# A change to a kernel

A Trainium2 kernel in raw Bass. Each change is traced through the code before it is run; then its result is given, and at the end why.

## The inputs

From the reference program:

~~~python
kernel_name = 'mk_prb_d1_jaxref_r4_e2b38f'
~~~

The reference program's inputs, by name, type and shape:

~~~text
L0_attn_hidden_states: float32 [2, 4096, 512]
L0_attn_Wq: float32 [512, 512]
L0_attn_Wk: float32 [512, 512]
L0_attn_Wv: float32 [512, 512]
L0_attn_Wb: float32 [512, 16]
L0_attn_o_norm_weight: float32 [32]
L0_attn_Wo: float32 [512, 512]
L0_ffn_gate_w: float32 [512, 1536]
L0_ffn_up_w: float32 [512, 1536]
L0_ffn_down_w: float32 [1536, 512]
L0_ffn_gate_scale: float32 [1536]
L0_ffn_up_scale: float32 [1536]
L0_ffn_down_scale: float32 [512]
~~~

## The kernel

This version passes the check below. Parts that the changes do not touch are left out, as marked.

~~~python
import concourse.bass as bass
from concourse import mybir
from contextlib import ExitStack
BATCH, LENGTH, DM = 2, 4096, 512
HEADS, DH = 16, 32
INNER = 1536
P = 128
SPAN_B = 256
SPANS = LENGTH // SPAN_B
TOK = BATCH * SPAN_B
TILES = TOK // P
CHUNK = 32
STEPS = SPAN_B // CHUNK
BC = BATCH * STEPS
QUADS = P // DH
MS = HEADS // QUADS
# ... lines 17 to 37 stand in the diff
SQUARE_ORDER = (5, 6, 7, 0, 1, 2, 3, 4)
# ... lines 39 to 41 left out
def bank_of(job):
    return job % 4 if job < JOB_DN + 3 else JOB_DN % 4
# ... lines 44 to 52 left out
def delta_block_kernel(nc: bass.Bass, x: bass.AP, wq: bass.AP, wk: bass.AP, wv: bass.AP, wb: bass.AP,
                       onw: bass.AP, wo: bass.AP, gate_w: bass.AP, up_w: bass.AP, down_w: bass.AP,
                       gate_s: bass.AP, up_s: bass.AP, down_s: bass.AP, out: bass.AP):
    F32, F16, BF16, I32 = mybir.dt.float32, mybir.dt.float16, mybir.dt.bfloat16, mybir.dt.int32
# ... lines 57 to 59 left out
    x_v = x.rearrange("b (i h p) d -> b i p h d", h=2, p=P)
    out_v = out.rearrange("b (i h p) d -> b i p h d", h=2, p=P)
    ctx = ExitStack()
    with ctx:
        def sb(name, shape, dt=F32):
            return ctx.enter_context(nc.sbuf_tensor(name, shape, dt))
        def sem(name):
            return ctx.enter_context(nc.semaphore(name))
        w_hi = sb("w_hi", [P, KT_, 3 * DM + P], F16)
        w_lo = sb("w_lo", [P, KT_, 3 * DM], F16)
        wo_hi = sb("wo_hi", [P, MS, DM], F16)
        wo_lo = sb("wo_lo", [P, MS, DM], F16)
        wgu = sb("wgu", [P, KT_, 2 * INNER], F16)
        wd = sb("wd", [P, IC, DM], BF16)
        xs = sb("xs", [P, 2, TILES, DM])
        xt_hi = sb("xt_hi", [P, KT_, TOK], F16)
        xt_lo = sb("xt_lo", [P, KT_, TOK], F16)
        f_hi = sb("f_hi", [P, IC, TOK], F16)
        f_lo = sb("f_lo", [P, IC, TOK], F16)
        sg = sb("sg", [P, 2, TOK])
        fuse = sb("fuse", [P, FUSE_RING, TOK])
        kpv = sb("kpv", [P, 3, MS * BC * DH])
        qt = sb("qt", [P, MS * BC, DH])
        kq = sb("kq", [P, MS * BC, 2, CHUNK])
        at = sb("at", [P, 2048])
        mt = sb("mt", [P, 2048])
# ... lines 86 to 90 left out
        beta = sb("beta", [P, MS * BC])
        ssk, ssq, sso = (sb(n, [P, MS * BC]) for n in ("ssk", "ssq", "sso"))
        rk, ro, newton = (sb(n, [P, MS * BC]) for n in ("rk", "ro", "newton"))
        q_scale = sb("q_scale", [P, 1])
        k_least = sb("k_least", [P, 1])
        beta_t = sb("beta_t", [P, 2, CHUNK])
        stats = sb("stats", [P, TILES, 6])
        mv = sb("mv", [P, TILES, 2])
        var_e = sb("var_e", [P, TILES])
        rstd = sb("rstd", [P, TILES])
# ... lines 101 to 103 left out
        neg_half = sb("neg_half", [P, MS * BC])
# ... lines 105 to 121 left out
        D = [ctx.enter_context(nc.psum_tensor(f"D{b}", [P, 512], F32)) for b in range(4)]
        T_all = ctx.enter_context(nc.psum_tensor("T", [P, 4, 512], F32))
        T = [T_all[:, b, :] for b in range(4)]
        chain_banks = lambda c: T_all[:, 2 * (c % 2):2 * (c % 2) + 2, 0:MS * 96].rearrange("p b (m a t) -> p b m a t", m=MS, a=3)
        pt, kt, vt = (kpv[:, i, :].rearrange("p (n d) -> p n d", d=DH) for i in range(3))
        grams = T_all[:, :, :].rearrange("p g (n a t) -> p (g n) a t", n=8, a=2)
# ... lines 128 to 138 stand in the diff
        ot_v = qt[:, :, :].rearrange("p (m b c) t -> p b c m t", m=MS, b=BATCH)
        f_f32 = f_hi[:, :, :].rearrange("p a b -> p (a b)").bitcast(F32)
        raw = [kq_flat[:, 0:INNER], kq_flat[:, INNER:2 * INNER], f_f32[:, 0:INNER], f_f32[:, INNER:2 * INNER]]
        f_f32 = f_lo[:, :, :].rearrange("p a b -> p (a b)").bitcast(F32)
        magic = [at[:, 0:INNER], mt[:, 0:INNER], f_f32[:, 0:INNER], f_f32[:, INNER:2 * INNER]]
# ... lines 144 to 150 stand in the diff
        v_rounded, p_rounded, wd_ready = sem("v_rounded"), sem("p_rounded"), sem("wd_ready")
        consts = sem("consts")
        amax_ready, amax_summed, scales_ready = sem("amax_ready"), sem("amax_summed"), sem("scales_ready")
# ... lines 154 to 158 left out
        var_ready, rstd_ready, xn_ready = sem("var_ready"), sem("rstd_ready"), sem("xn_ready")
        xt_hi_ready, xt_lo_ready = sem("xt_hi_ready"), sem("xt_lo_ready")
# ... lines 161 to 165 left out
        m_ready, zero_ready, diag_ready, beta_ready = sem("m_ready"), sem("zero_ready"), sem("diag_ready"), sem("beta_ready")
        tt_ready, p_ready = sem("tt_ready"), sem("p_ready")
        u_ready, w_ready, r_ready, s_ready = sem("u_ready"), sem("w_ready"), sem("r_ready"), sem("s_ready")
        ws_read, ds_read = sem("ws_read"), sem("ds_read")
        sg_ready, f_ready, fhi_ready, flo_ready = sem("sg_ready"), sem("f_ready"), sem("fhi_ready"), sem("flo_ready")
        dn_ready, acc_ready, wo_added = sem("dn_ready"), sem("acc_ready"), sem("wo_added")
# ... lines 172 to 179 stand in the diff
            if n < GU_PIECES:
# ... lines 181 to 187 left out
        def _(sp):
            def load_piece(n):
                if n < GU_PIECES:
                    src, dst = (gate_w, up_w)[n % 2][(n // 2) * P:(n // 2 + 1) * P, :], raw[slot(n)]
                else:
                    r = 3 * (n - GU_PIECES) * P
# ... lines 194 to 200 stand in the diff
                sp.dma_start(dst[:, :, :].rearrange("p n d -> p (n d)").rearrange("p (k c) -> p k c", k=KT_),
                             src.rearrange("(k p) c -> p k c", p=P)).then_inc(w_loaded[n], 16)
            sp.dma_start(wb_raw[:, :, :], wb.rearrange("(k p) c -> p k c", p=P)).then_inc(w_loaded[3], 16)
# ... lines 204 to 212 left out
            for i in range(2, PIECES - V_PIECES):
                sp.wait_ge(p_rounded, i - 1)
                load_piece(V_PIECES + i)
# ... lines 216 to 245 stand in the diff
                for h in range(QUADS):
                    s = slice(32 * h, 32 * h + 32)
                    last = nc.tensor.matmul(out[s], lhs[s], rhs[s], start=start, stop=True, skip_group_check=shared)
                return last
            def transpose_xn(j, bank):
# ... lines 251 to 266 stand in the diff
                pe.wait_ge(xn_ready, j + 1)
                if j == 3:
                    pe.wait_ge(xt_lo_ready, 1)
                transpose_xn(j, b)
            for i, n in enumerate(SQUARE_ORDER):
                pe.wait_ge(sq_ready, i + 1)
                for c in range(IC):
                    last = nc.tensor.matmul(T[0][:, 12 * n + c:12 * n + c + 1], squares[i % 2][:, c * P:(c + 1) * P], ones[:, :],
                                            start=True, stop=True)
# ... lines 276 to 285 stand in the diff
                            if job:
                                pe.wait_ge(dn_ready, since(TILES))
                        elif job == JOB_DN + 3:
                            pe.wait_ge(dn_ready, since(TILES, 1))
                        elif before in JOB_K:
                            pe.wait_ge(k_sq, since(MS, JOB_K.index(before) + 1))
                        elif before in JOB_Q:
                            pe.wait_ge(q_sq, since(MS, JOB_Q.index(before) + 1))
                        elif before == JOB_B:
# ... lines 295 to 318 stand in the diff
                        c = side * INNER + ic * P
# ... lines 320 to 337 left out
                    pe.wait_ge(xt_lo_ready, since(TILES, TILES))
                    for job in range(5):
                        project(job)
# ... lines 341 to 361 stand in the diff
                    pe.wait_ge(kt_ready, since(MS, MS))
                    pe.wait_ge(vk_ready, since(1, 1))
                    for g in range(8):
# ... lines 365 to 369 left out
                            pe.wait_ge(u_ready, since(8, g - 3))
# ... lines 371 to 378 stand in the diff
                            pe.wait_ge(flo_ready, since(IC, 3 * part + 3))
                            pe.wait_ge(wd_ready, 1)
                        for ic in range(3 * part, 3 * part + 3):
                            nc.tensor.matmul(D[bank][:, :], f_hi[:, ic, j * P:(j + 1) * P], wd[:, ic, :], start=ic == 0, stop=False)
                            last = nc.tensor.matmul(D[bank][:, :], f_lo[:, ic, j * P:(j + 1) * P], wd[:, ic, :],
                                                    start=False, stop=ic == IC - 1)
                        if part == 3:
# ... lines 386 to 392 stand in the diff
                            pe.wait_ge(w_ready, since(8, 8))
# ... lines 394 to 409 left out
                        for b in range(BATCH):
                            for m in range(MS):
                                pc = m * BC + b * STEPS + c
                                last = quads(T[2 * (c % 2) + b][:, 96 * m + 32:96 * m + 96], vt[:, pc, :],
# ... lines 414 to 422 stand in the diff
                project_out(j, j, last=True)
        @block.scalar
        def _(act):
# ... lines 426 to 438 left out
            for i, n in enumerate(SQUARE_ORDER):
# ... lines 440 to 445 left out
                nc.scalar.activation(squares[i % 2], wgu[:, n // 2, (n % 2) * INNER:(n % 2 + 1) * INNER],
# ... lines 447 to 456 stand in the diff
                    nc.scalar.activation(mt[:, :], o_wide, ACT.Square, scale=q_scale[:, :]).then_inc(o_sq, 1)
                    def evacuate_k(m):
                        full(("job", JOB_K[m]))
                        bank = bank_of(JOB_K[m])
                        nc.scalar.activation(kq[:, m * BC:(m + 1) * BC, 0, :], D[bank][:, :].rearrange("p (n t) -> p n t", t=CHUNK),
                                             ACT.Copy).then_inc(kwide_ready, 1)
                        if m == 2:
                            act.wait_ge(acc_ready, since(TILES))
                        nc.scalar.activation(k_sqs[m], D[bank][:, :], ACT.Square).then_inc(k_sq, 1)
                    def evacuate_q(m):
                        full(("job", JOB_Q[m]))
                        bank = bank_of(JOB_Q[m])
                        nc.scalar.activation(kq[:, m * BC:(m + 1) * BC, 1, :], D[bank][:, :].rearrange("p (n t) -> p n t", t=CHUNK),
                                             ACT.Copy).then_inc(qwide_ready, 1)
                        nc.scalar.activation(flat(pt)[:, m * TOK:(m + 1) * TOK], D[bank][:, :],
# ... lines 472 to 484 stand in the diff
                    for m in range(MS):
                        act.wait_ge(v_raw, since(MS, m + 1))
                        v_group = flat(vt)[:, m * TOK:(m + 1) * TOK]
# ... lines 488 to 495 stand in the diff
                        if ic >= 2:
                            act.wait_ge(f_ready, since(IC, ic - 1))
# ... lines 498 to 501 left out
                    def copy_u(g):
                        act.wait_ge(w_ready, since(8, g + 1))
                        nc.scalar.activation(vt[:, 8 * g:8 * g + 8, :],
                                             T[g % 4][:, :].rearrange("p (n a d) -> p n a d", n=8, a=2)[:, :, 1, :],
                                             ACT.Copy).then_inc(u_ready, 1)
# ... lines 507 to 513 stand in the diff
                        ins.then_inc(wd_ready, 1)
# ... lines 515 to 517 left out
                    for c in range(STEPS):
                        if c in XT_AT:
                            full(("xt", XT_AT[c]))
# ... lines 521 to 536 stand in the diff
            pool.wait_ge(consts, 1)
# ... lines 538 to 567 left out
            def inverse_root(x, y, step, after_last):
                for n in range(NEWTONS):
# ... lines 570 to 577 left out
                    last = nc.gpsimd.tensor_tensor(y, y, newton[:, :], ALU.mult)
# ... lines 579 to 591 stand in the diff
                        steps[0] += 1
# ... lines 593 to 618 stand in the diff
                return nc.vector.bn_stats(stats[:, j, :], xs[:, par, j, :])
            def layer_norm_apply(j, par):
                return nc.vector.tensor_scalar(xn[:, j, :], xs[:, par, j, :], mv[:, j, 0:1], rstd[:, j:j + 1],
                                               ALU.subtract, ALU.mult)
            def low_xt(j, bank):
                nc.vector.tensor_tensor(xt_lo[:, :, j * P:(j + 1) * P], D[bank][:, :].rearrange("p (k n) -> p k n", k=KT_),
                                        xt_hi[:, :, j * P:(j + 1) * P], ALU.subtract).then_inc(xt_lo_ready, 1)
            done = [0]
            def one(ins):
# ... lines 628 to 634 stand in the diff
                one(nc.vector.bn_aggr(mv[:, j, :], stats[:, j, :]))
            nc.vector.tensor_scalar(var_e[:, :], mv[:, :, 1], LN_EPS, None, ALU.add).then_inc(var_ready, 1)
# ... lines 637 to 709 left out
            def gate_up_scale():
# ... lines 711 to 714 left out
                one(nc.vector.tensor_scalar(row_inv[:, :].bitcast(I32), b_a[:, :].bitcast(I32), float(14 << 23), None, ALU.subtract))
# ... lines 716 to 734 stand in the diff
                        steps[0] += 1
                        return steps[0]
                    def after(n):
                        dve.wait_ge(v_step, since(V_STEPS, n))
                    def full(job):
                        dve.wait_ge(dense_done, since(DENSE, XT_FIRST + DONE["job", job] + 1))
                        return bank_of(job)
# ... lines 742 to 753 left out
                    def b_to_tokens():
                        bank = full(JOB_B)
                        nc.vector.transpose(bt[:, :, :].rearrange("p c q -> p (c q)"), D[bank][:, :]).then_inc(b_raw, 1)
                        dve.wait_ge(b_raw, since(1, 1))
                        nc.vector.tensor_tensor(tb[:, :, :], bt[:, :, 0:MS].rearrange("p c m -> p m c"),
                                                bt[:, :, MS:2 * MS].rearrange("p c m -> p m c"), ALU.add).then_inc(b_summed, 1)
                    def beta_over_k(s):
                        half = slice(32 * s, 32 * s + 32)
                        after(steps[0])
                        step(nc.vector.tensor_scalar(ssk[:, half], ssk[:, half], k_least[:, :], None, ALU.max))
                        dve.wait_ge(tb_ready, since(1, 1))
                        step(nc.vector.tensor_scalar(beta[:, half], tb[:, :, :].rearrange("p m c -> p (m c)")[:, half], 0.5, 0.5,
                                                     ALU.mult, ALU.add))
                        after(steps[0])
                        step(nc.vector.reciprocal(rk[:, half], ssk[:, half]))
                        after(steps[0])
# ... lines 770 to 777 stand in the diff
                                                     apply_transpose=True))
                    q_summed = [0, 0]
                    diagonal = lambda s: t_flat[:, 1024 * s:1024 * (s + 1):CHUNK + 1]
                    def read_grams(s):
                        problems = slice(32 * s, 32 * s + 32)
                        dve.wait_ge(tiled_done, since(TILED, 4 * s + 4))
                        dve.wait_ge(on_ready, since(1, 1))
                        nc.vector.transpose(m_prob[:, s], grams[:, :, 0, :].rearrange("p n j -> p j n")).then_inc(m_ready, 1)
# ... lines 786 to 826 stand in the diff
                        nc.vector.tensor_tensor(f_lo[:, ic, :], fuse[:, ic % FUSE_RING, :], f_hi[:, ic, :],
                                                ALU.subtract).then_inc(flo_ready, 1)
                    def fuse_tile(ic):
                        bank = full(gate_up_job(2 * ic + 1))
                        dve.wait_ge(sg_ready, since(IC, ic + 1))
                        if ic:
                            low_part(ic - 1)
                        dve.wait_ge(flo_ready, since(IC, max(0, ic + 1 - FUSE_RING)))
                        nc.vector.scalar_tensor_tensor(fuse[:, ic % FUSE_RING, :], D[bank][:, :], usf[:, ic:ic + 1], sg[:, ic % 2, :],
                                                       ALU.mult, ALU.mult).then_inc(f_ready, 1)
# ... lines 837 to 845 left out
                    def products(j):
                        rows, cols = CHUNK - 1 - j, j + 1
# ... lines 848 to 862 stand in the diff
                        nc.vector.tensor_tensor(vt[:, :, :], vt[:, :, :], per_token(rk), ALU.mult).then_inc(vk_ready, 1)
                    for op in range(2 * (CHUNK - 1)):
# ... lines 865 to 872 left out
                        if op in FUSE_AT:
# ... lines 874 to 890 stand in the diff
                            dve.wait_ge(flo_ready, since(IC, IC))
                        dve.wait_ge(acc_ready, since(TILES, max(0, j - 1)))
                        nc.vector.tensor_tensor(fuse[:, j % 2, :], D[bank][:, :], ds_row[:, :], ALU.mult).then_inc(dn_ready, 1)
                    for c in range(STEPS):
# ... lines 895 to 898 left out
                            dve.wait_ge(u_ready, since(8, 8))
# ... lines 900 to 917 stand in the diff
                        nc.vector.tensor_tensor(state[:, :, :, :], state[:, :, :, :], blocks(outer_p), ALU.add).then_inc(s_ready, 1)
# ... lines 919 to 931 stand in the diff
                count[0] += 1
                return count[0]
            def after(n):
                dve.wait_ge(v_step, V_STEPS * SPANS + n)
# ... lines 936 to 947 left out
            for m in range(MS):
                after(step(nc.vector.transpose(pt[:, m * BC:(m + 1) * BC, :], per_token(ro)[:, m * BC:(m + 1) * BC, :])))
                nc.vector.scalar_tensor_tensor(o_wide[:, groups[m]], o_wide[:, groups[m]], q_scale[:, :], flat(pt)[:, groups[m]],
# ... lines 951 to 957 stand in the diff
                y = xs[:, 1, j, :]
                nc.vector.scalar_tensor_tensor(y, D[j][:, :], w_inv[:, 4:5], y, ALU.mult, ALU.add).then_inc(wo_added, 1)
# ... lines 960 to 977 left out
~~~

## The check

Each version is built for the chip and then run in the instruction-level simulator with its race detector on. The run must end, and the outputs must be finite and agree with the reference within bounds. A version can fail by a data race, a semaphore race, a deadlock, NaN or inf, wrong values, a read of memory that it has not written, or a refusal by the build. The simulator fills memory that was never written with NaN and refuses most reads of bytes that still belong to an earlier tile.

## Change 1, to the kernel above

~~~diff
--- before.py
+++ after.py
@@ -17,21 +17,23 @@
 KT_ = DM // P
 IC = INNER // P
 LN_EPS = O_EPS = 1e-05
-JOB_K, JOB_B, JOB_Q, JOB_V, JOB_WO, JOB_GU, JOB_DN = (0, 3, 5, 7), 2, (1, 4, 6, 8), (9, 10, 11, 12), 13, 17, 41
+TURNS = 4
+JOB_K, JOB_B, JOB_Q, JOB_V, JOB_WO, JOB_GU, JOB_DN = (0, 2, 4, 7), 5, (1, 3, 6, 8), (9, 10, 11, 12), (13, 14, 39, 40), 15, 41
 PROJECTIONS = 13
 XT_BANKS = [0, 2, 3, 0]
 NEXT_XT_BANK = 0
 DENSE, XT_FIRST = 49, 4
-XT_AT = {2: 0, 3: 1, 4: 2, 5: 3}
+XT_AT = {2: 0, 3: 1, 5: 2, 6: 3}
 TILED = 32
 DONE_UW, DONE_CHAIN = 8, 16
 V_STEPS, P_STEPS = 92, 23
 FUSE_RING = 4
 SQUARE_SLOT = (2, 3, 0, 1)
-V_AT = {0: 0, 4: 1, 9: 2, 13: 3}
-OUT_AT = {17: 0, 20: 1, 22: 2, 25: 3}
-VK_AT = 23
-FUSE_AT = {27: 0, 31: 1, 34: 2, 37: 3, 40: 4, 43: 5, 46: 6, 50: 7, 54: 8, 60: 9}
+V_AT = {0: 0, 2: 1, 7: 2, 12: 3}
+OUT_AT = {16: 0, 18: 1}
+VK_AT = 18
+FUSE_AT = {20: 0, 24: 1, 27: 2, 30: 3, 33: 4, 36: 5, 39: 6, 42: 7, 45: 8, 49: 9, 53: 10, 58: 11}
+STATS_AT, AGGREGATE_AT, APPLY_AT = {2: 1}, {0: 0, 3: 1}, {1: 0, 4: 1}
 NEWTONS = 3
 GU_PIECES, PIECES = 2 * KT_, 2 * KT_ + 4
 V_PIECES = 5
@@ -128,11 +130,14 @@
         t_flat = at[:, :]
         t_prob = t_flat.rearrange("p (g i c) -> p g i c", g=2, i=CHUNK)
         m_prob = mt[:, :].rearrange("p (g j i) -> p g j i", g=2, j=CHUNK)
-        tt = mt[:, :].rearrange("p (n t) -> p n t", t=CHUNK)
+        tt = mt[:, :].rearrange("p (g t n) -> p g t n", g=2, t=CHUNK)
         xn = at[:, :].rearrange("p (j d) -> p j d", j=TILES)
-        o_hi, o_lo = f_hi[:, IC - MS:, :], f_lo[:, IC - MS:, :]
         kq_flat = kq[:, :, :, :].rearrange("p n a t -> p (n a t)")
         o_wide = qt[:, :, :].rearrange("p n t -> p (n t)")
+        o_half = o_wide.bitcast(F16)
+        o_hi, o_lo = (o_half[:, i * MS * TOK:(i + 1) * MS * TOK].rearrange("p (m n) -> p m n", m=MS) for i in range(2))
+        last_hi, last_lo = f_hi[:, IC - MS:, :], f_lo[:, IC - MS:, :]
+        o_normed = at[:, :]
         o_sqs = mt[:, :].rearrange("p (n t) -> p n t", t=CHUNK)
         k_sqs = [fuse[:, SQUARE_SLOT[m], :] for m in range(MS)]
         u_v = vt[:, :, :].rearrange("p (m b c) d -> p b c m d", m=MS, b=BATCH)
@@ -144,7 +149,7 @@
         squares = [fuse[:, 2 * i:2 * i + 2, :].rearrange("p a b -> p (a b)").bitcast(BF16)[:, 0:INNER] for i in range(2)]
         slot = lambda n: n % 2 if n < V_PIECES else 2 + (n - V_PIECES) % 2
         dense_done, tiled_done = sem("dense_done"), sem("tiled_done")
-        x_loaded, y_stored = sem("x_loaded"), sem("y_stored")
+        x_loaded, y_stored = [sem(f"x_loaded{b}") for b in range(BATCH)], sem("y_stored")
         w_loaded = [sem(f"w_loaded{n}") for n in range(5)]
         small_loaded = sem("small_loaded")
         stage_loaded = [sem(f"stage_loaded{n}") for n in range(4)]
@@ -172,8 +177,8 @@
         o_ready, o_sq, sso_ready, ro_ready = sem("o_ready"), sem("o_sq"), sem("sso_ready"), sem("ro_ready")
         on_ready, ohi_ready, olo_ready = sem("on_ready"), sem("ohi_ready"), sem("olo_ready")
         v_step, p_step = sem("v_step"), sem("p_step")
-        def at_span(it, par, per_span, n=0):
-            return it * (2 * per_span) + (par * per_span + n)
+        def at_span(it, turn, per_span, n=0, turns=TURNS):
+            return it * (turns * per_span) + (turn * per_span + n)
         def round_piece(ops, n, one):
             w, c = raw[slot(n)], magic[slot(n)]
             one(ops.tensor_tensor(w, w, c, ALU.add))
@@ -194,7 +199,7 @@
                     src, dst = down_w[r:r + 3 * P, :].rearrange("(c p) d -> p c d", p=P), raw[slot(n)].rearrange("p (c d) -> p c d", c=3)
                 sp.dma_start(dst, src).then_inc(stage_loaded[slot(n)], 16)
             for b in range(BATCH):
-                sp.dma_start(xs[:, 0, 2 * b:2 * b + 2, :], x_v[b, 0]).then_inc(x_loaded, 16)
+                sp.dma_start(xs[:, 0, 2 * b:2 * b + 2, :], x_v[b, 0]).then_inc(x_loaded[b], 16)
             for n, (dst, src) in enumerate(((qt, wq), (kt, wk), (vt, wv))):
                 if n in (0, 2):
                     load_piece(V_PIECES + n // 2)
@@ -216,30 +221,34 @@
                 if 4 <= i < V_PIECES + 2:
                     sp.wait_ge(v_rounded, i - 3)
                     load_piece(i - 2)
-            def load_x(span, par):
-                for b in range(BATCH):
-                    sp.dma_start(xs[:, par, 2 * b:2 * b + 2, :], x_v[b, span]).then_inc(x_loaded, 16)
-            def store_y(span, par):
-                for b in range(BATCH):
-                    sp.dma_start(out_v[b, span], xs[:, par, 2 * b:2 * b + 2, :]).then_inc(y_stored, 16)
-            sp.wait_ge(wo_added, TILES)
-            load_x(1, 1)
+            def load_x(span, par, b):
+                sp.dma_start(xs[:, par, 2 * b:2 * b + 2, :], x_v[b, span]).then_inc(x_loaded[b], 16)
+            def store_y(span, par, b):
+                sp.dma_start(out_v[b, span], xs[:, par, 2 * b:2 * b + 2, :]).then_inc(y_stored, 16)
+            for b in range(BATCH):
+                sp.wait_ge(wo_added, 2 * b + 2)
+                load_x(1, 1, b)
             with sp.Fori(0, (SPANS - 2) // 2) as it:
                 for par in range(2):
-                    sp.wait_ge(wo_added, at_span(it, par, TILES, 2 * TILES))
-                    sp.nop(nofuse=True)
-                    store_y(it * 2 + par, par)
-                    sp.wait_ge(y_stored, at_span(it, par, 32, 32))
-                    sp.nop(nofuse=True)
-                    load_x(it * 2 + (par + 2), par)
+                    for b in range(BATCH):
+                        sp.wait_ge(wo_added, at_span(it, par, TILES, TILES + 2 * b + 2, turns=2))
+                        sp.nop(nofuse=True)
+                        store_y(it * 2 + par, par, b)
+                        sp.wait_ge(y_stored, at_span(it, par, 32, 16 * b + 16, turns=2))
+                        sp.nop(nofuse=True)
+                        load_x(it * 2 + (par + 2), par, b)
             sp.wait_ge(wo_added, TILES * SPANS)
-            store_y(SPANS - 2, 0)
+            for b in range(BATCH):
+                store_y(SPANS - 2, 0, b)
             sp.wait_ge(y_stored, 32 * (SPANS - 1))
-            load_x(0, 0)
+            for b in range(BATCH):
+                load_x(0, 0, b)
             sp.wait_ge(wo_added, TILES * (SPANS + 1))
-            store_y(SPANS - 1, 1)
+            for b in range(BATCH):
+                store_y(SPANS - 1, 1, b)
             sp.wait_ge(y_stored, 32 * SPANS)
-            sp.wait_ge(x_loaded, 32 * (SPANS + 1))
+            for b in range(BATCH):
+                sp.wait_ge(x_loaded[b], 16 * (SPANS + 1))
         @block.tensor
         def _(pe):
             def quads(out, lhs, rhs, start=True, shared=False):
@@ -251,16 +260,16 @@
                 for k in range(KT_):
                     last = nc.tensor.transpose(D[bank][:, k * P:(k + 1) * P], xn[:, j, k * P:(k + 1) * P], ident[:, :])
                 last.then_inc(dense_done, 1)
-            def project_out(j, bank, last=False):
-                n = 0
-                for m in range(MS):
+            def project_out(j, bank, last=False, groups=range(MS)):
+                hi, lo = (last_hi, last_lo) if last else (o_hi, o_lo)
+                for m in groups:
                     if last:
                         pe.wait_ge(olo_ready, SPANS + m + 1)
-                    for o_part, w in ((o_hi, wo_hi), (o_lo, wo_hi), (o_hi, wo_lo)):
+                    for n, (o_part, w) in enumerate(((hi, wo_hi), (lo, wo_hi), (hi, wo_lo))):
                         ins = nc.tensor.matmul(D[bank][:, :], o_part[:, m, j * P:(j + 1) * P], w[:, m, :],
-                                                start=n == 0, stop=n == 3 * MS - 1)
-                        n += 1
-                ins.then_inc(dense_done, 1)
+                                                start=m == 0 and n == 0, stop=m == MS - 1 and n == 2)
+                if MS - 1 in groups:
+                    ins.then_inc(dense_done, 1)
             pe.wait_ge(consts, 2)
             for j in range(TILES):
                 b = XT_BANKS[j]
@@ -276,10 +285,11 @@
                 last.then_inc(norms_full, 1)
             pe.wait_ge(proj_ready, 5)
             pe.wait_ge(ffn_ready, 1)
-            def two_spans(it):
-                for par in range(2):
+            def some_spans(it):
+                for turn in range(TURNS):
+                    par = turn % 2
                     def since(per_span, n=0):
-                        return at_span(it, par, per_span, n)
+                        return at_span(it, turn, per_span, n)
                     def take(job):
                         before = job - 4
                         if before < 0:
@@ -295,24 +305,24 @@
                             pe.wait_ge(b_raw, since(1, 1))
                         elif before in JOB_V:
                             pe.wait_ge(v_raw, since(MS, JOB_V.index(before) + 1))
-                        elif before < JOB_GU:
-                            pe.wait_ge(wo_added, since(TILES, before - JOB_WO + 1))
+                        elif before in JOB_WO:
+                            pe.wait_ge(wo_added, since(TILES, JOB_WO.index(before) + 1))
                         else:
                             half = before - JOB_GU
                             pe.wait_ge(f_ready if half % 2 else sg_ready, since(IC, half // 2 + 1))
                         return bank_of(job)
-                    def project(job):
-                        bank = take(job)
-                        group = (4, 0, 12, 5, 1, 6, 2, 7, 3, 8, 9, 10, 11)[job]
+                    def project(job, first=0, end=12):
+                        bank = bank_of(job) if first else take(job)
+                        group = (4, 0, 5, 1, 6, 12, 2, 7, 3, 8, 9, 10, 11)[job]
                         cols = slice(group * P, (group + 1) * P)
                         parts = ((w_hi, xt_hi), (w_hi, xt_lo), (w_lo, xt_hi))[:2 if job == JOB_B else 3]
-                        n = 0
-                        for k in range(KT_):
-                            for w, xp in parts:
-                                last = nc.tensor.matmul(D[bank][:, :], w[:, k, cols], xp[:, k, :],
-                                                        start=n == 0, stop=n == len(parts) * KT_ - 1)
-                                n += 1
-                        last.then_inc(dense_done, 1)
+                        products = [(k, w, xp) for k in range(KT_) for w, xp in parts]
+                        for n in range(first, min(end, len(products))):
+                            k, w, xp = products[n]
+                            last = nc.tensor.matmul(D[bank][:, :], w[:, k, cols], xp[:, k, :],
+                                                    start=n == 0, stop=n == len(products) - 1)
+                        if n == len(products) - 1:
+                            last.then_inc(dense_done, 1)
                     def gate_up(half):
                         bank = take(gate_up_job(half))
                         ic, side = divmod(half, 2)
@@ -341,21 +351,23 @@
                     pe.wait_ge(bound2_ready, 1)
                     gram(0)
                     gram(1)
-                    project(5)
+                    project(JOB_B)
                     gram(2)
                     gram(3)
                     project(6)
                     project(7)
-                    project(8)
                     gram(4)
                     gram(5)
+                    project(8)
+                    project(9, end=4)
                     gram(6)
                     gram(7)
-                    for job in range(9, PROJECTIONS):
+                    project(9, first=4)
+                    for job in range(10, PROJECTIONS):
                         project(job)
                     pe.wait_ge(olo_ready, since(1, 1))
-                    for j in range(TILES):
-                        project_out(j, take(JOB_WO + j))
+                    for j in range(2):
+                        project_out(j, take(JOB_WO[j]))
                     pe.wait_ge(p_rounded, GU_PIECES - V_PIECES)
                     for half in range(2 * IC):
                         gate_up(half)
@@ -371,8 +383,12 @@
                         pe.nop(nofuse=True)
                         for n in range(8):
                             pc = 8 * g + n
-                            last = quads(T[g % 4][:, 64 * n:64 * n + 64], tt[:, pc, :], kpv[:, 1:3, pc * DH:(pc + 1) * DH])
+                            last = quads(T[g % 4][:, 64 * n:64 * n + 64], tt[:, pc // 32, :, pc % 32], kpv[:, 1:3, pc * DH:(pc + 1) * DH])
                         last.then_inc(tiled_done, 1)
+                        if g % 2:
+                            j, half = 2 + g // 4, g // 2 % 2
+                            bank = bank_of(JOB_WO[j]) if half else take(JOB_WO[j])
+                            project_out(j, bank, groups=range(2 * half, 2 * half + 2))
                     def down(j, part):
                         bank = bank_of(JOB_DN + j)
                         if j == 0:
@@ -386,7 +402,7 @@
                             last.then_inc(dense_done, 1)
                     def transpose_next(j):
                         pe.wait_ge(xn_ready, since(TILES, TILES + j + 1))
-                        pe.wait_ge(*((f_ready, since(IC, IC)) if j == 0 else (xt_lo_ready, since(TILES, TILES + j))))
+                        pe.wait_ge(*((wo_added, since(TILES, TILES)) if j == 0 else (xt_lo_ready, since(TILES, TILES + j))))
                         transpose_xn(j, NEXT_XT_BANK)
                     for c in range(STEPS):
                         if c == 0:
@@ -414,9 +430,9 @@
                                              kpv[:, 0:2, pc * DH:(pc + 1) * DH], start=False, shared=True)
                         last.then_inc(tiled_done, 1)
                         down(c // 2, 2 * (c % 2) + 1)
-            two_spans(0)
-            with pe.Fori(1, SPANS // 2) as it:
-                two_spans(it)
+            some_spans(0)
+            with pe.Fori(1, SPANS // TURNS) as it:
+                some_spans(it)
             pe.wait_ge(dn_ready, TILES * SPANS)
             pe.wait_ge(xt_lo_ready, TILES * (SPANS + 1))
             for j in range(TILES):
@@ -447,10 +463,11 @@
                                      ACT.Square).then_inc(sq_ready, 1)
             act.wait_ge(ffn_ready, 1)
             flat = lambda t: t[:, :, :].rearrange("p n d -> p (n d)")
-            def two_spans(it, first=False):
-                for par in range(2):
+            def some_spans(it, first=False):
+                for turn in range(TURNS):
+                    par = turn % 2
                     def since(per_span, n=0):
-                        return at_span(it, par, per_span, n)
+                        return at_span(it, turn, per_span, n)
                     def full(name):
                         act.wait_ge(dense_done, since(DENSE, XT_FIRST + DONE[name] + 1))
                     act.wait_ge(o_ready, since(STEPS))
@@ -472,13 +489,13 @@
                                              ACT.Square, scale=w_inv[:, 0:1]).then_inc(q_sq, 1)
                     evacuate_k(0)
                     evacuate_q(0)
+                    evacuate_k(1)
+                    evacuate_q(1)
+                    evacuate_k(2)
+                    act.wait_ge(on_ready, since(1, 1))
+                    nc.scalar.activation(o_hi, o_normed.rearrange("p (m n) -> p m n", m=MS), ACT.Copy).then_inc(ohi_ready, 1)
                     act.wait_ge(b_summed, since(1, 1))
                     nc.scalar.activation(tb[:, :, :], tb[:, :, :], ACT.Tanh, scale=w_inv[:, 3:4]).then_inc(tb_ready, 1)
-                    evacuate_k(1)
-                    evacuate_q(1)
-                    act.wait_ge(on_ready, since(1, 1))
-                    nc.scalar.activation(o_hi, o_wide.rearrange("p (m n) -> p m n", m=MS), ACT.Copy).then_inc(ohi_ready, 1)
-                    evacuate_k(2)
                     evacuate_q(2)
                     evacuate_k(3)
                     evacuate_q(3)
@@ -488,8 +505,6 @@
                         nc.scalar.activation(v_group, v_group, ACT.Silu, scale=w_inv[:, 2:3]).then_inc(v_ready, 1)
                     def high_part(ic):
                         act.wait_ge(f_ready, since(IC, ic + 1))
-                        if ic == IC - MS:
-                            act.wait_ge(olo_ready, since(1, 1))
                         nc.scalar.activation(f_hi[:, ic, :], fuse[:, ic % FUSE_RING, :], ACT.Copy).then_inc(fhi_ready, 1)
                     def silu_gate(ic):
                         full(("job", gate_up_job(2 * ic)))
@@ -507,7 +522,7 @@
                     for ic in range(IC):
                         silu_gate(ic)
                     high_part(IC - 1)
-                    if first and par == 0:
+                    if first and turn == 0:
                         act.wait_ge(p_rounded, PIECES - V_PIECES)
                         for ic in range(IC):
                             ins = nc.scalar.activation(wd[:, ic, :], wd[:, ic, :], ACT.Identity, scale=row_inv[:, ic:ic + 1])
@@ -521,16 +536,16 @@
                             evacuate_xt(XT_AT[c], NEXT_XT_BANK)
                         act.wait_ge(ds_read, since(STEPS, c + 1))
                         nc.scalar.activation(ot_v[:, :, c], chain_banks(c)[:, :, :, 1, :], ACT.Copy).then_inc(o_ready, 1)
-            two_spans(0, first=True)
-            with act.Fori(1, SPANS // 2) as it:
-                two_spans(it)
+            some_spans(0, first=True)
+            with act.Fori(1, SPANS // TURNS) as it:
+                some_spans(it)
             act.wait_ge(o_ready, STEPS * SPANS)
             groups = [slice(m * TOK, (m + 1) * TOK) for m in range(MS)]
             for group in groups:
                 nc.scalar.activation(mt[:, group], o_wide[:, group], ACT.Square, scale=q_scale[:, :]).then_inc(o_sq, 1)
             for m in range(MS):
                 act.wait_ge(on_ready, SPANS + m + 1)
-                nc.scalar.activation(o_hi[:, m, :], o_wide[:, groups[m]], ACT.Copy).then_inc(ohi_ready, 1)
+                nc.scalar.activation(last_hi[:, m, :], o_wide[:, groups[m]], ACT.Copy).then_inc(ohi_ready, 1)
         @block.gpsimd
         def _(pool):
             nc.gpsimd.memset(ident[:, :], 0.0).then_inc(consts, 1)
@@ -579,13 +594,14 @@
                     if n < NEWTONS - 1:
                         step(last)
                 return last
-            def o_norm(it, par, step, after_last):
-                pool.wait_ge(sso_ready, at_span(it, par, 1, 1))
+            def o_norm(it, turn, step, after_last):
+                pool.wait_ge(sso_ready, at_span(it, turn, 1, 1))
                 inverse_root(sso[:, :], ro[:, :], step, after_last).then_inc(ro_ready, 1)
-            def two_spans(it):
-                for par in range(2):
+            def some_spans(it):
+                for turn in range(TURNS):
+                    par = turn % 2
                     def since(per_span, n=0):
-                        return at_span(it, par, per_span, n)
+                        return at_span(it, turn, per_span, n)
                     steps = [0]
                     def step(ins):
                         ins.then_inc(p_step, 1)
@@ -593,26 +609,28 @@
                     def after_last():
                         pool.wait_ge(p_step, since(P_STEPS, steps[0]))
                         pool.nop(nofuse=True)
-                    pool.wait_ge(xt_lo_ready, since(TILES, TILES))
+                    o_norm(it, turn, step, after_last)
+                    pool.wait_ge(olo_ready, since(1, 1))
                     pool.nop(nofuse=True)
                     nc.gpsimd.memset(t_flat, 0.0).then_inc(zero_ready, 1)
-                    o_norm(it, par, step, after_last)
                     pool.wait_ge(ssk_ready, since(1, 1))
                     step(inverse_root(ssk[:, :], rk[:, :], step, after_last))
                     after_last()
                     nc.gpsimd.tensor_tensor(rk[:, :], rk[:, :], ssk[:, :], ALU.mult).then_inc(k_norm_ready, 1)
-                    pool.wait_ge(var_ready, since(1, 2))
-                    nc.gpsimd.tensor_tensor(rstd[:, :], var_e[:, :], neg_half[:, 0:TILES], ALU.pow).then_inc(rstd_ready, 1)
                     assert steps[0] == P_STEPS, steps
+                    for b in range(BATCH):
+                        two = slice(2 * b, 2 * b + 2)
+                        pool.wait_ge(var_ready, since(BATCH, b + 2))
+                        nc.gpsimd.tensor_tensor(rstd[:, two], var_e[:, two], neg_half[:, two], ALU.pow).then_inc(rstd_ready, 1)
                     def add_down(j):
                         pool.wait_ge(dn_ready, since(TILES, j + 1))
                         pool.nop(nofuse=True)
                         nc.gpsimd.tensor_tensor(xs[:, par, j, :], xs[:, par, j, :], fuse[:, j % 2, :], ALU.add).then_inc(acc_ready, 1)
                     for j in range(TILES):
                         add_down(j)
-            two_spans(0)
-            with pool.Fori(1, SPANS // 2) as it:
-                two_spans(it)
+            some_spans(0)
+            with pool.Fori(1, SPANS // TURNS) as it:
+                some_spans(it)
         @block.vector
         def _(dve):
             def layer_norm_stats(j, par):
@@ -628,7 +646,8 @@
                 ins.then_inc(set_v, 1)
                 done[0] += 1
                 dve.wait_ge(set_v, done[0])
-            dve.wait_ge(x_loaded, 32)
+            for b in range(BATCH):
+                dve.wait_ge(x_loaded[b], 16)
             for j in range(TILES):
                 one(layer_norm_stats(j, 0))
             for j in range(TILES):
@@ -716,19 +735,20 @@
                 one(nc.vector.tensor_tensor(usf[:, :], us[:, :], row_fs[:, :], ALU.mult))
             def root_guess(x, y):
                 return nc.vector.tensor_scalar(y.bitcast(I32), x.bitcast(I32), -0.5, float(0x5F3759DF), ALU.mult, ALU.add)
-            def o_sums(it, par, after, step):
-                dve.wait_ge(o_sq, at_span(it, par, 1, 1))
+            def o_sums(it, turn, after, step):
+                dve.wait_ge(o_sq, at_span(it, turn, 1, 1))
                 after(step(nc.vector.tensor_reduce(sso[:, :], o_sqs, AX, ALU.add, apply_transpose=True)))
                 after(step(nc.vector.scalar_tensor_tensor(sso[:, :], sso[:, :], 1.0 / DH, ssq[:, :], ALU.mult, ALU.add)))
                 root_guess(sso[:, :], ro[:, :]).then_inc(sso_ready, 1)
-            def o_scale(it, par, after, step):
-                dve.wait_ge(ro_ready, at_span(it, par, 1, 1))
+            def o_scale(it, turn, after, step):
+                dve.wait_ge(ro_ready, at_span(it, turn, 1, 1))
                 after(step(nc.vector.transpose(o_sqs, per_token(ro))))
-                nc.vector.scalar_tensor_tensor(o_wide, o_wide, q_scale[:, :], mt[:, :], ALU.mult, ALU.mult).then_inc(on_ready, 1)
-            def two_spans(it, first=False):
-                for par in range(2):
+                nc.vector.scalar_tensor_tensor(o_normed, o_wide, q_scale[:, :], mt[:, :], ALU.mult, ALU.mult).then_inc(on_ready, 1)
+            def some_spans(it, first=False):
+                for turn in range(TURNS):
+                    par = turn % 2
                     def since(per_span, n=0):
-                        return at_span(it, par, per_span, n)
+                        return at_span(it, turn, per_span, n)
                     steps = [0]
                     def step(ins):
                         ins.then_inc(v_step, 1)
@@ -770,8 +790,9 @@
                         step(nc.vector.tensor_tensor(beta[:, half], beta[:, half], rk[:, half], ALU.mult))
                         after(steps[0])
                         nc.vector.transpose(beta_t[:, s], beta[:, half]).then_inc(beta_ready, 1)
+                    def set_diagonal(s):
                         dve.wait_ge(zero_ready, since(1, 1))
-                        nc.vector.transpose(diagonal(s), beta[:, half]).then_inc(diag_ready, 1)
+                        nc.vector.transpose(diagonal(s), beta[:, 32 * s:32 * s + 32]).then_inc(diag_ready, 1)
                     def q_sum(m):
                         dve.wait_ge(q_sq, since(MS, m + 1))
                         q_summed[m // 2] = step(nc.vector.tensor_reduce(ssq[:, m * BC:(m + 1) * BC], pt[:, m * BC:(m + 1) * BC, :], AX, ALU.add,
@@ -786,41 +807,46 @@
                         after(q_summed[s])
                         nc.vector.tensor_tensor(pt[:, problems, :], grams[:, :, 1, :],
                                                 causal[:, :].unsqueeze(1).to_broadcast([P, 32, CHUNK]), ALU.mult).then_inc(p_ready, 1)
+                    def times_beta(s):
                         dve.wait_ge(m_ready, since(2, s + 1))
                         dve.wait_ge(beta_ready, since(2, s + 1))
                         solved[0] = step(nc.vector.tensor_tensor(m_prob[:, s], m_prob[:, s],
                                                                  beta_t[:, s].unsqueeze(1).to_broadcast([P, CHUNK, CHUNK]), ALU.mult))
                     def o_low():
                         dve.wait_ge(ohi_ready, since(1, 1))
-                        nc.vector.tensor_tensor(o_lo, o_wide.rearrange("p (m n) -> p m n", m=MS), o_hi, ALU.subtract).then_inc(olo_ready, 1)
+                        nc.vector.tensor_tensor(o_lo, o_normed.rearrange("p (m n) -> p m n", m=MS), o_hi, ALU.subtract).then_inc(olo_ready, 1)
                     solved = [0]
-                    if first and par == 0:
+                    if first and turn == 0:
                         gate_up_bound()
-                    o_sums(it, par, after, step)
+                    o_sums(it, turn, after, step)
                     k_sum(0)
                     k_to_tokens(0)
-                    b_to_tokens()
                     q_sum(0)
                     k_sum(1)
                     k_to_tokens(1)
-                    beta_over_k(0)
-                    o_scale(it, par, after, step)
-                    if first and par == 0:
+                    q_sum(1)
+                    o_scale(it, turn, after, step)
+                    if first and turn == 0:
                         gate_up_scale()
-                    q_sum(1)
-                    read_grams(0)
                     k_sum(2)
+                    b_to_tokens()
                     k_to_tokens(2)
                     o_low()
+                    read_grams(0)
+                    beta_over_k(0)
+                    times_beta(0)
                     q_sum(2)
                     k_sum(3)
                     k_to_tokens(3)
                     beta_over_k(1)
                     root_guess(ssk[:, :], rk[:, :]).then_inc(ssk_ready, 1)
+                    set_diagonal(0)
+                    set_diagonal(1)
                     q_sum(3)
                     after(steps[0])
                     step(nc.vector.tensor_scalar(ssq[:, :], ssq[:, :], 1e-24, O_EPS, ALU.max, ALU.mult))
                     read_grams(1)
+                    times_beta(1)
                     dve.wait_ge(diag_ready, since(2, 2))
                     def low_part(ic):
                         dve.wait_ge(fhi_ready, since(IC, ic + 1))
@@ -848,15 +874,34 @@
                         return outer_v[:, 0:2 * rows * cols].rearrange("p (g i c) -> p g i c", g=2, c=cols)
                     def t_transposed(s):
                         after(solved[0])
-                        nc.vector.transpose(tt[:, 32 * s:32 * s + 32, :].rearrange("p n t -> p t n"), t_prob[:, s]).then_inc(tt_ready, 1)
+                        nc.vector.transpose(tt[:, s], t_prob[:, s]).then_inc(tt_ready, 1)
                     def read_w(g):
                         dve.wait_ge(tiled_done, since(TILED, DONE_UW + g + 1))
                         nc.vector.transpose(kq[:, 8 * g:8 * g + 8, 0, :],
                                             T[g % 4][:, :].rearrange("p (n a d) -> p n a d", n=8, a=2)[:, :, 0, :]).then_inc(w_ready, 1)
                     def add_out(j):
-                        bank = full(JOB_WO + j)
+                        bank = full(JOB_WO[j])
                         y = xs[:, 1 - par, j, :]
                         nc.vector.scalar_tensor_tensor(y, D[bank][:, :], w_inv[:, 4:5], y, ALU.mult, ALU.add).then_inc(wo_added, 1)
+                    def read_statistics(b):
+                        dve.wait_ge(x_loaded[b], since(16, 32))
+                        dve.nop(nofuse=True)
+                        for j in (2 * b, 2 * b + 1):
+                            measured[0] = step(layer_norm_stats(j, 1 - par))
+                    def aggregate(b):
+                        after(measured[0])
+                        dve.nop(nofuse=True)
+                        for j in (2 * b, 2 * b + 1):
+                            measured[0] = step(nc.vector.bn_aggr(mv[:, j, :], stats[:, j, :]))
+                        after(measured[0])
+                        two = slice(2 * b, 2 * b + 2)
+                        nc.vector.tensor_scalar(var_e[:, two], mv[:, two, 1], LN_EPS, None, ALU.add).then_inc(var_ready, 1)
+                    def apply_norm(b):
+                        dve.wait_ge(rstd_ready, since(BATCH, b + 2))
+                        dve.wait_ge(tt_ready, since(2, 2))
+                        for j in (2 * b, 2 * b + 1):
+                            layer_norm_apply(j, 1 - par).then_inc(xn_ready, 1)
+                    measured = [0]
                     def values_by_k():
                         dve.wait_ge(v_ready, since(MS, MS))
                         dve.wait_ge(k_norm_ready, since(1, 1))
@@ -874,17 +919,15 @@
                             fuse_tile(FUSE_AT[op])
                         (off_rows if op % 2 else row_products)(op // 2)
                     t_transposed(0)
-                    fuse_tile(10)
                     t_transposed(1)
-                    fuse_tile(11)
-                    dve.wait_ge(x_loaded, since(32, 64))
-                    dve.nop(nofuse=True)
                     for g in range(8):
                         read_w(g)
                         if g == 1:
                             low_part(IC - 1)
-                        if g > 3:
-                            step(layer_norm_stats(g - 4, 1 - par))
+                        if g == 4:
+                            add_out(2)
+                    read_statistics(0)
+                    add_out(3)
                     def read_down(j):
                         bank = full(JOB_DN + j)
                         if j == 0:
@@ -900,18 +943,10 @@
                         dve.wait_ge(ws_read, since(STEPS, c + 1))
                         u = u_v[:, :, c]
                         nc.vector.tensor_tensor(u, u, blocks(outer_v), ALU.subtract).then_inc(r_ready, 1)
-                        if c == 0:
-                            after(steps[0])
-                            dve.nop(nofuse=True)
-                            for j in range(TILES):
-                                step(nc.vector.bn_aggr(mv[:, j, :], stats[:, j, :]))
-                            after(steps[0])
-                            nc.vector.tensor_scalar(var_e[:, :], mv[:, :, 1], LN_EPS, None, ALU.add).then_inc(var_ready, 1)
-                        elif c < 3:
-                            dve.wait_ge(rstd_ready, since(1, 2))
-                            dve.wait_ge(tt_ready, since(2, 2))
-                            for j in (2 * c - 2, 2 * c - 1):
-                                layer_norm_apply(j, 1 - par).then_inc(xn_ready, 1)
+                        if c in AGGREGATE_AT:
+                            aggregate(AGGREGATE_AT[c])
+                        if c in APPLY_AT:
+                            apply_norm(APPLY_AT[c])
                         dve.wait_ge(tiled_done, since(TILED, DONE_CHAIN + 2 * c + 2))
                         nc.vector.transpose(blocks(outer_p), chain_banks(c)[:, :, :, 2, :]).then_inc(ds_read, 1)
                         dve.wait_ge(ds_read, since(STEPS, c + 1))
@@ -919,13 +954,15 @@
                         if c in XT_AT:
                             dve.wait_ge(xt_hi_ready, since(TILES, TILES + XT_AT[c] + 1))
                             low_xt(XT_AT[c], NEXT_XT_BANK)
+                        if c in STATS_AT:
+                            read_statistics(STATS_AT[c])
                         if c in (2, 4, 6):
                             read_down(c // 2 - 1)
                     read_down(3)
                     assert steps[0] == V_STEPS, steps
-            two_spans(0, first=True)
-            with dve.Fori(1, SPANS // 2) as it:
-                two_spans(it)
+            some_spans(0, first=True)
+            with dve.Fori(1, SPANS // TURNS) as it:
+                some_spans(it)
             count = [0]
             def step(ins):
                 ins.then_inc(v_step, 1)
@@ -951,7 +988,7 @@
                                                ALU.mult, ALU.mult).then_inc(on_ready, 1)
             for m in range(MS):
                 dve.wait_ge(ohi_ready, SPANS + m + 1)
-                nc.vector.tensor_tensor(o_lo[:, m, :], o_wide[:, groups[m]], o_hi[:, m, :], ALU.subtract).then_inc(olo_ready, 1)
+                nc.vector.tensor_tensor(last_lo[:, m, :], o_wide[:, groups[m]], last_hi[:, m, :], ALU.subtract).then_inc(olo_ready, 1)
             dve.wait_ge(acc_ready, TILES * SPANS)
             for j in range(TILES):
                 dve.wait_ge(dense_done, XT_FIRST + SPANS * DENSE + j + 1)
~~~

### Trace

1. The hunks in order.
   - Constants: `TURNS = 4`, new job numbers, `JOB_WO` a tuple, new `XT_AT`, `V_AT`, `OUT_AT`, `FUSE_AT`, and `STATS_AT`/`AGGREGATE_AT`/`APPLY_AT`.
   - Views: `tt` layout; `o_hi`/`o_lo` move from `f_hi`/`f_lo` to `qt` bytes; `last_hi`/`last_lo`; `o_normed` over `at`.
   - `x_loaded` becomes two semaphores; `at_span` gets `turns`.
   - SP: loads and stores split per batch `b`.
   - PE: `project_out` by groups; `project` with `first`/`end`; gram order; WO jobs 2 and 3 moved among the `g` products; `transpose_next` waits `wo_added`.
   - ACT: evacuation order, `o_hi` source, one wait dropped in `high_part`.
   - Pool: memset of `t_flat` after `olo_ready`; `rstd` per batch.
   - DVE: reordered sums, `set_diagonal`, `times_beta`; statistics per batch; `add_out(2)` and `add_out(3)` late.

2. Job numbers and banks. K = 0,2,4,7; B = 5; Q = 1,3,6,8; V = 9..12; WO = 13,14,39,40; gate/up = 15..38; down = 41..44. That is 45 jobs plus 4 transposes = 49 = `DENSE`. The group tuple gives job 0→4, 1→0, 2→5, 3→1, 4→6, 5→12, 6→2, 7→7, 8→3, which matches K from 4, Q from 0 and B = 12. Job 5 has 8 products (`min(end, 8)`), so it stays off `w_lo` column 12. The lines forming `DONE` are left out; they are not judged.

3. Bank reuse through `take`. Job 39 has `before` = 35, half 20, so it waits for `sg_ready` 11. Job 40 has half 21, so `f_ready` 11. Job 43 has `before` = 39, which is in `JOB_WO` at index 2, so `wo_added` 3. Bank 0 last holds job 40, and `transpose_next(0)` waits `wo_added, since(TILES, TILES)`, after `add_out(3)` has read it. Those lines cover the bank moves.

4. Split accumulation. `project(9, end=4)` issues products 0..3 and no increment; `gram(6)` and `gram(7)` go to `T`; `project(9, first=4)` issues 4..11 with `stop` at 11 and the single increment. `project_out` with groups (0,1) then (2,3) starts only at m=0, n=0 and increments only when 3 is in `groups`. The Trainium skill on PSUM says a matmul without `first_mm` adds where the bit is set; no other group enters that D bank in between, so the sum holds.

5. Does `o_hi` in `qt` overwrite live data? `o_wide` is 2048 fp32 per partition, so 4096 fp16; each half takes 2048 = 4·512. ACT writes `o_hi` after `on_ready`, which the DVE op reading `o_wide` increments. PE reads it after `olo_ready`. The next writer, `ot_v`, follows `ds_read`, which follows a `tiled_done` from chain matmuls issued after all `project_out`. The skill's tensor-engine page states that matmuls complete in program order, so the reads are over.

6. Does `o_normed` in `at` clash with `xn`? DVE wrote `low_xt` for the previous span after `xt_hi_ready`, itself after PE's transposes. Pool's memset of `t_flat` now waits `olo_ready`, after both readers (ACT by way of `ohi_ready`, DVE `o_low`). No gap is found there.

7. Early-phase order. DVE `o_low` needs `ohi_ready`; ACT issues it after `evacuate_k(2)`, needing job 4, which PE issues before any gram. `gram(4)` needs the first half of the grams read; DVE reaches `read_grams(0)` after `b_to_tokens`, job 5, which waits only `q_sq` 1. `gram(6)` follows job 8. The early phase advances.

8. Load counts, first trips. Each batch semaphore gets 16 from the initial load, and 16 from `load_x(1, 1, b)` after `wo_added` 2b+2. Turn 0 `read_statistics(0)` waits `x_loaded[0]` for `since(16, 32)` = 32. `add_out(0)` and `add_out(1)` stand at ops 16 and 18, so `wo_added` is 2 already, then 3 at `g == 4`; the load for b=0 proceeds. `read_statistics(0)` passes, and `add_out(3)` makes it 4 for b=1, read at c=2.

9. Middle trip. Turn 1 waits `x_loaded[0]` ≥ 48. SP's loop at it=0, par=0, b=0 waits `wo_added` 0+0+4+2 = 6, which turn 1 reaches after its `add_out(1)`; it stores, waits `y_stored` 16 and loads. So in the loop the b=0 load needs only two of the four additions of the turn. Only one store is in flight at each `y_stored` wait.

10. Last trip. The suspicion: does the tail of SP keep this per-batch release? The loop runs `(SPANS - 2) // 2` = 7 trips of two, so 14 loads per batch. With the two earlier ones `x_loaded[0]` stands at 16·16 = 256. The next load is in the tail, after
    `sp.wait_ge(wo_added, TILES * SPANS)`
    which is 64, then the stores of span 14, then `sp.wait_ge(y_stored, 32 * (SPANS - 1))`, then `load_x(0, 0, b)`.

11. DVE in turn 15 has it=3, turn=3. `dve.wait_ge(x_loaded[b], since(16, 32))` for b=0 is 3·64 + 3·16 + 32 = 272. That needs the 17th load, the tail's `load_x(0, 0, 0)`. At this point `wo_added` is 15·4 = 60 plus `add_out(0)`, `add_out(1)` and `add_out(2)` = 63. The order is
    `read_statistics(0)`
    `add_out(3)`
    so the 64th increment stands behind the wait on the same engine queue.

12. Can anything else supply it? `wo_added` is incremented only by `add_out`'s op and by DVE's final loop, both after the blocked wait. `x_loaded[0]` is incremented only by SP's loads, and SP is blocked at 64. In the old code the wait on `x_loaded` also preceded the statistics, but all four WO additions were at ops 17..25, so 64 was reached first.

13. PE then finishes what it can and stops at waits on DVE; ACT and Pool likewise. The fault depends on counts alone, so it occurs on every schedule that reaches turn 15.

14. Weighing. Steps 2 to 7 show no certain earlier fault, though the left-out lines leave some orders unseen. The cycle in steps 10 to 12 is complete: DVE waits for 272 on `x_loaded[0]`, SP waits for 64 on `wo_added`, and 63 is the most DVE can give. The forecast is a hang in the last span.

Verdict before the run: it deadlocks (chance of passing: 3 in 100).

### Result

The version deadlocked.

~~~text
DeadlockException: Deadlock detected!
simulate(): machine quiescent with 8 timeline(s) still parked — deadlock:
  Core 0: DVE waits for SP, SP waits for DVE.
  The program has branches, so an instruction said to be still to come may never run.
  Core 0: DVE is stuck at I-21625 (EventSemaphore, just before kernel.py:637): x_loaded0 (Sem102) is 256 and must be >= 272. SP I-185 (DMACopy, kernel.py:225) would add 16, but comes 2 instructions after I-182, where SP is stuck.
  Core 0: SP is stuck at I-182 (DMACopy, kernel.py:227): wo_added (Sem168) is 63 and must be >= 64. DVE I-19006 (TensorScalarPtr, kernel.py:885) adds 1 on each pass of its loop, and DVE is stuck in that loop at I-21625; 19 more instructions would add to it.
  Core 0: ACT is stuck at I-15753 (Activation, kernel.py:538): ds_read (Sem161) is 120 and must be >= 121. DVE I-19400 (StreamTranspose, kernel.py:951) adds 1 on each pass of its loop, and DVE is stuck in that loop at I-21625; 31 more instructions would add to it.
  Core 0: PE is stuck at I-13501 (EventSemaphore, just before kernel.py:257): r_ready (Sem158) is 120 and must be >= 121. DVE I-19386 (TensorTensor, kernel.py:945) adds 1 on each pass of its loop, and DVE is stuck in that loop at I-21625; 31 more instructions would add to it.
  Core 0: PL is stuck at I-16818 (TensorTensor, kernel.py:624): var_ready (Sem132) is 31 and must be >= 32. DVE I-19396 (TensorScalarPtr, kernel.py:898) adds 1 on each
~~~

## Trying a fix

Steps 10 to 12 found it: DVE's wait for 272 on x_loaded0 (256) needs SP's tail load, and SP's wait for 64 on wo_added (63) needs the later add_out(3). The tail must release, store and reload each batch separately, as the loop does.

~~~diff
--- before.py
+++ after.py
@@ -238,9 +238,8 @@
                         sp.nop(nofuse=True)
                         load_x(it * 2 + (par + 2), par, b)
-            sp.wait_ge(wo_added, TILES * SPANS)
             for b in range(BATCH):
+                sp.wait_ge(wo_added, TILES * (SPANS - 1) + 2 * b + 2)
                 store_y(SPANS - 2, 0, b)
-            sp.wait_ge(y_stored, 32 * (SPANS - 1))
-            for b in range(BATCH):
+                sp.wait_ge(y_stored, 32 * (SPANS - 2) + 16 * b + 16)
                 load_x(0, 0, b)
             sp.wait_ge(wo_added, TILES * (SPANS + 1))
~~~

Batch 0 now needs `wo_added` 62, which `add_out(1)` supplies; its store brings `y_stored` from 448 to 464 and its load `x_loaded[0]` to 272. Batch 1 follows at 64 and 480. One store is in flight at each wait, and the final totals stay unchanged. The remaining risk is a fault in the last span, the closing code or the output values, none of which the stopped run reached; passing is likely. Chance of passing: 89 in 100.

The patched version passed the check.

The pass confirms that the patch cures the deadlock and that nothing later fails the check; the patched version was not run on a chip. The tail keeps the change's release per batch, but SP now issues the second store of span 14 only after the first has landed. The forecast's last span as something "none of which the stopped run reached" is wrong, since DVE stopped inside turn 15. Its "One store is in flight at each wait" holds for the new waits, not for SP's final `y_stored` wait, which follows two stores.

## Why change 1 failed

A wait at the head of an in-order queue cannot be released by an increment that stands later in that queue, here by way of SP. The rule comes from the code's counts and the message. In the kernel before the change, all four additions in `OUT_AT` came before DVE's wait on `x_loaded`, so the tail's whole-span wait could be met. A chip would hang too (not run): the Trainium skill on debugging hangs lists an unsatisfiable set of semaphore waits as a cause.

The trace in hindsight. The forecast was right, and steps 10 to 12, which decided it, hold. Step 13's parking is borne out by the message: ACT, PE and Pool wait on DVE increments.

Step 2 leaves `DONE` unjudged. Step 3's wait for job 43 rests on a left-out line, since the printed `down` uses `bank_of` and not `take`. Steps 7 and 8 lean on the left-out body of `gram` and on the left-out use of `OUT_AT`. The stop in turn 15 shows that the earlier turns did not deadlock. The patched version, which differs only in SP's tail, settles the remaining doubts for the simulator's check. No second fault showed.

To carry over. When a change moves a wait ahead of an increment on the same engine, follow what the wait needs through the other engines, and recount the semaphores in the peeled tail as well as in the loop, with the final turn's numbers.
